# A change to a kernel

A Trainium2 kernel in Tile for eight cores. Each change is traced through the code before it is run; then its result is given, and at the end why.

## The reference

~~~python
import numpy as np
import jax
import jax.numpy as jnp
def _softmax(x, axis=-1):
    return jax.nn.softmax(x, axis=axis)
def _gelu(x):
    return jax.nn.gelu(x, approximate=True)
def _silu(x):
    return jax.nn.silu(x)
def _sigmoid(x):
    return jax.nn.sigmoid(x)
def _layernorm(x, axis=-1, eps=1e-05):
    m = jnp.mean(x, axis=axis, keepdims=True)
    v = jnp.var(x, axis=axis, keepdims=True)
    return (x - m) / jnp.sqrt(v + eps)
def _scatter_add(tgt, idx, src, axis=0):
    return tgt.at[idx].add(src)
def _segment_sum(src, seg, n):
    return jax.ops.segment_sum(src, seg, n)
kernel_name = 'mk_adj_resnorm_d2_adj_r2_0a1044'
def setup_float32(seed: int=0):
    np.random.seed(seed)
    _w = jnp.asarray
    def _rec_inputs():
        import jax
        import jax.numpy as jnp
        _gk = jax.random.key(0)
        x = -0.000125 + 0.9999 * jax.random.normal(jax.random.fold_in(_gk, 1), (128, 128, 128), jnp.float32)
        _w = (1.0 + jnp.arange(128, dtype=jnp.float32)) ** (-0.5)
        _w = _w / _w.mean()
        _pij = jnp.clip(0.03125 * _w[:, None] * _w[None, :], 0.0, 1.0)
        _a = jax.random.uniform(jax.random.fold_in(_gk, 2), (128, 128)) < _pij
        _a = jnp.logical_or(_a, jnp.swapaxes(_a, -1, -2))
        _a = jnp.logical_or(_a, jnp.eye(128, dtype=bool))
        _af = _a.astype(jnp.float32)
        _af = _af * jax.random.uniform(jax.random.fold_in(_gk, 3), (128, 128), jnp.float32, 0.05, 0.000488281)
        adj = _af
        return (x, adj)
    x, adj = _rec_inputs()
    def _L0_gnn_setup():
        import jax, jax.numpy as jnp
        import numpy as np
        B, T, D, H = (64, 1024, 128, 128)
        MAX_SKIP = 4
        def _lstm_last(Wih, Whh, bih, bhh, xs):
            N, _, Hd = xs.shape
            bias = bih + bhh
            def step(carry, x_t):
                h, c = carry
                g = x_t @ Wih.T + h @ Whh.T + bias
                i, f, gg, o = jnp.split(g, 4, axis=-1)
                c = jax.nn.sigmoid(f) * c + jax.nn.sigmoid(i) * jnp.tanh(gg)
                h = jax.nn.sigmoid(o) * jnp.tanh(c)
                return ((h, c), None)
            init = (jnp.zeros((N, Hd), xs.dtype), jnp.zeros((N, Hd), xs.dtype))
            (h_last, _), _ = jax.lax.scan(step, init, jnp.swapaxes(xs, 0, 1))
            return h_last
        key = jax.random.key(0)
        ks = jax.random.split(key, 8)
        s = 0.05
        x = jax.random.normal(ks[0], (B, T, D), jnp.float32)
        adj = jax.random.uniform(ks[1], (T, T), jnp.float32) / T
        Wg0 = jax.random.normal(ks[2], (D, H), jnp.float32) * s
        bg0 = jnp.zeros((H,), jnp.float32)
        Wg1 = jax.random.normal(ks[3], (H, H), jnp.float32) * s
        bg1 = jnp.zeros((H,), jnp.float32)
        Wih = jax.random.normal(ks[4], (MAX_SKIP, 4 * H, H), jnp.float32) * s
        Whh = jax.random.normal(ks[5], (MAX_SKIP, 4 * H, H), jnp.float32) * s
        bih = jax.random.normal(ks[6], (MAX_SKIP, 4 * H), jnp.float32) * s
        bhh = jax.random.normal(ks[7], (MAX_SKIP, 4 * H), jnp.float32) * s
        return dict(x=x, adj=adj, Wg0=Wg0, bg0=bg0, Wg1=Wg1, bg1=bg1, Wih=Wih, Whh=Whh, bih=bih, bhh=bhh)
    _L0_gnn_all = _L0_gnn_setup()
    _L0_gnn_in = {k: v for k, v in _L0_gnn_all.items() if k in ('Wg0', 'bg0', 'Wg1', 'bg1', 'Wih', 'Whh', 'bih', 'bhh')}
    del _L0_gnn_all
    def _L1_gnn_setup():
        import jax, jax.numpy as jnp
        import numpy as np
        B, J, F_IN, F_OUT = (8192, 17, 128, 128)
        key = jax.random.key(0)
        k1, k2, k3, k4 = jax.random.split(key, 4)
        gain = 1.414
        bound = gain * np.sqrt(6.0 / (F_IN + F_OUT))
        W = jax.random.uniform(k2, (3, F_IN, F_OUT), dtype=jnp.float32, minval=-bound, maxval=bound)
        stdv = 1.0 / np.sqrt(F_OUT)
        bias = jax.random.uniform(k4, (F_OUT,), dtype=jnp.float32, minval=-stdv, maxval=stdv)
        return {'x': jax.random.normal(k1, (B, J, F_IN), dtype=jnp.float32), 'W': W, 'adj': jax.random.uniform(k3, (J, J), dtype=jnp.float32), 'bias': bias}
    _L1_gnn_all = _L1_gnn_setup()
    _L1_gnn_in = {k: v for k, v in _L1_gnn_all.items() if k in ('W', 'bias')}
    del _L1_gnn_all
    return {'x': x, 'adj': adj, 'L0_gnn_Wg0': _L0_gnn_in['Wg0'], 'L0_gnn_bg0': _L0_gnn_in['bg0'], 'L0_gnn_Wg1': _L0_gnn_in['Wg1'], 'L0_gnn_bg1': _L0_gnn_in['bg1'], 'L0_gnn_Wih': _L0_gnn_in['Wih'], 'L0_gnn_Whh': _L0_gnn_in['Whh'], 'L0_gnn_bih': _L0_gnn_in['bih'], 'L0_gnn_bhh': _L0_gnn_in['bhh'], 'L1_gnn_W': _L1_gnn_in['W'], 'L1_gnn_bias': _L1_gnn_in['bias']}
def reference_float32(x, adj, L0_gnn_Wg0, L0_gnn_bg0, L0_gnn_Wg1, L0_gnn_bg1, L0_gnn_Wih, L0_gnn_Whh, L0_gnn_bih, L0_gnn_bhh, L1_gnn_W, L1_gnn_bias):
    import jax
    import jax.numpy as jnp
    def _L0_gnn_ref(x, adj, Wg0, bg0, Wg1, bg1, Wih, Whh, bih, bhh):
        import jax, jax.numpy as jnp
        import numpy as np
        B, T, D, H = (64, 1024, 128, 128)
        MAX_SKIP = 4
        def _lstm_last(Wih, Whh, bih, bhh, xs):
            N, _, Hd = xs.shape
            bias = bih + bhh
            def step(carry, x_t):
                h, c = carry
                g = x_t @ Wih.T + h @ Whh.T + bias
                i, f, gg, o = jnp.split(g, 4, axis=-1)
                c = jax.nn.sigmoid(f) * c + jax.nn.sigmoid(i) * jnp.tanh(gg)
                h = jax.nn.sigmoid(o) * jnp.tanh(c)
                return ((h, c), None)
            init = (jnp.zeros((N, Hd), xs.dtype), jnp.zeros((N, Hd), xs.dtype))
            (h_last, _), _ = jax.lax.scan(step, init, jnp.swapaxes(xs, 0, 1))
            return h_last
        h = jax.nn.relu(jnp.einsum('ts,bsh->bth', adj, x @ Wg0 + bg0))
        h = jax.nn.relu(jnp.einsum('ts,bsh->bth', adj, h @ Wg1 + bg1))
        Bv, Tv, Hd = h.shape
        for p in range(1, MAX_SKIP + 1):
            nw = Tv // p
            wins = h[:, :nw * p, :].reshape(Bv * nw, p, Hd)
            last = _lstm_last(Wih[p - 1], Whh[p - 1], bih[p - 1], bhh[p - 1], wins)
            idx = jnp.arange(nw) * p + (p - 1)
            h = h.at[:, idx, :].set(last.reshape(Bv, nw, Hd))
        return h
    def _L1_gnn_ref(x, W, adj, bias):
        import jax, jax.numpy as jnp
        import numpy as np
        B, J, F_IN, F_OUT = (8192, 17, 128, 128)
        adj_0 = jnp.diag(jnp.diagonal(adj))
        adj_1 = jnp.triu(adj, k=1)
        adj_2 = jnp.tril(adj, k=-1)
        h = jnp.einsum('bjf,kfo->kbjo', x, W)
        out = jnp.einsum('ij,bjo->bio', adj_0, h[0]) + jnp.einsum('ij,bjo->bio', adj_1, h[1]) + jnp.einsum('ij,bjo->bio', adj_2, h[2])
        return out + bias[None, None, :]
    x = _layernorm(x + _L0_gnn_ref(x, adj, L0_gnn_Wg0, L0_gnn_bg0, L0_gnn_Wg1, L0_gnn_bg1, L0_gnn_Wih, L0_gnn_Whh, L0_gnn_bih, L0_gnn_bhh), axis=-1)
    x = _layernorm(x + _L1_gnn_ref(x, L1_gnn_W, adj, L1_gnn_bias), axis=-1)
    return x
_drawn_inputs = setup_float32
def setup_float32(seed=0):
    import zlib
    import numpy as np
    out = dict(_drawn_inputs(seed))
    spreads = {'L0_gnn_bg0': (0.0, 0.8), 'L0_gnn_bg1': (0.0, 0.8)}
    factors = {'L0_gnn_Wg0': 8.0,
     'L0_gnn_Wg1': 8.0,
     'L0_gnn_Wih': 8.0,
     'L0_gnn_Whh': 8.0,
     'L0_gnn_bih': 2.76,
     'L0_gnn_bhh': 2.811}
    for name, (base, spread) in spreads.items():
        noise = np.random.default_rng([zlib.crc32(name.encode()), seed]).standard_normal(out[name].shape)
        drawn = base * np.exp(spread * noise) if base else spread * noise
        out[name] = jnp.asarray(drawn.astype(out[name].dtype))
    for name, factor in factors.items():
        out[name] = (out[name] * factor).astype(out[name].dtype)
    return out
def setup_inputs():
    return {k: jnp.asarray(v).astype(jnp.bfloat16) for k, v in setup_float32(0).items()}
def reference(**inputs):
    out = reference_float32(**{k: v.astype(jnp.float32) for k, v in inputs.items()})
    return jax.tree.map(lambda v: v.astype(jnp.bfloat16), out)
~~~

## The kernel

This version passes the check below. Parts that the changes do not touch are left out, as marked.

~~~python
from contextlib import ExitStack
import concourse.bass as bass
import concourse.tile as tile
from concourse import mybir
from concourse.libnrt import (
    TRN2_NUM_CORES_PER_NODE,
    PhysicalAddress,
    get_dma_mask_from_physical,
    logical_to_physical_core_id,
)
from concourse.kernels.custom_comms.operand import DstId, remote_transfer
from concourse.masks import make_identity
BF = mybir.dt.bfloat16
F32 = mybir.dt.float32
ALU = mybir.AluOpType
ACT = mybir.ActivationFunctionType
P = 128
NB = 16
HB = 4
# ... lines 20 to 25 stand in the diff
LAT = {PE: 0.20, AC: 0.14, DV: 0.13, PO: 0.14, SP: 0.0, DM: 1.3}
class Bank:
    def __init__(self, kind="bank"):
        self.kind = kind
        self.readers = 0
        self.idx = None
        self.done = []
class Op:
    def __init__(self, impl, deps, alloc, free, off, name, at):
        self.impl, self.deps, self.alloc, self.free, self.off, self.name, self.at = impl, deps, alloc, free, off, name, at
        self.succ = []
        self.bl = 0.0
        self.end = None
        self.start = 0.0
        self.eng = None
class Sched:
# ... lines 42 to 48 stand in the diff
        for d in deps:
            d.succ.append(o)
        for b in free:
# ... lines 52 to 93 stand in the diff
                b.idx = min((v, i) for i, v in enumerate(banks[b.kind]) if v is not None)[1]
                banks[b.kind][b.idx] = None
            for b in o.free:
                b.done.append(o.end + LAT[e])
                if len(b.done) == b.readers:
                    banks[b.kind][b.idx] = max(b.done)
# ... lines 100 to 105 stand in the diff
        assert len(order) == len(self.ops)
        order.sort(key=lambda o: o.start)
        return order
    @staticmethod
    def fill(order, fn):
        res, work, busy = [], [], 0.0
        for o in order:
            if o.eng == PE:
                while o.start - busy > 0.13:
                    d = 0.11 * (2.0 if busy < COLD else 1.0)
                    if busy >= COLD:
                        used = sum(max(0.0, e - max(s, busy - 3.4)) for s, e in work)
                        if used > FILL * 3.4:
                            busy += 0.05
                            continue
                    x = Op({PE: (d, fn)}, (), (), (), 0.0, "fill", 0.0)
                    x.eng, x.start, x.end = PE, busy, busy + d
                    res.append(x)
                    work.append((x.start, x.end))
                    busy += d
                busy = max(busy, o.end)
                work.append((o.start, o.end))
# ... lines 128 to 134 stand in the diff
    return 1.04e-3 * cols + 0.066
def dvb(cols):
    return 0.52e-3 * cols + 0.068
def pol(cols):
    return 1.75e-3 * cols + 0.1
def input_shard_spec():
    return {"x": (("core_a", "core_b", "hbm"), None, None)}
def kernel(tc, ins, outs):
    nc = tc.nc
    out = outs[0]
    NH = NB // HB
    NP = NB // 2
    S = Sched({"bank": 7, "big": 40, "S": 12, "sm": 16})
    V, G, A_, T = nc.vector, nc.gpsimd, nc.scalar, nc.tensor
    with ExitStack() as es:
        cst = es.enter_context(tc.tile_pool(name="cst", bufs=1))
        pp = es.enter_context(tc.tile_pool(name="pp", bufs=1, space=bass.MemoryType.PSUM))
        psum = [pp.tile([P, 512], F32, name=f"bank{i}") for i in range(8)]
        def pb(b, *shape, dt=F32):
            ap = psum[b.idx][:]
            if dt != F32:
                ap = ap.bitcast(dt)
            n = 1
            for v in shape:
                n *= v
            ap = ap[:, 0:n]
            if len(shape) == 2:
                ap = ap.rearrange("p (a b) -> p a b", b=shape[1])
            return ap
        def ct(shape, name, dt=BF):
            return cst.tile(shape, dt, name=name)
        work = {k: [ct([P, n], f"{k}{i}") for i in range(S.pools[k])] for k, n in (("big", 512), ("S", 768), ("sm", 256))}
        every = [ct([P, 8, 2 * P], f"every{h}") for h in range(NP)]
        adj_sb = ct([P, P], "adj_sb")
        x_sb = [ct([P, HB, P], f"x{h}") for h in range(NH)]
        wg0, wg1 = ct([P, P], "wg0"), ct([P, P], "wg1")
        bg0, bg1 = ct([P, P], "bg0"), ct([P, P], "bg1")
        brow = ct([P, 4, P], "brow")
        w1, b1 = ct([P, 3, P], "w1"), ct([1, P], "b1")
        V.memset(bg0[:], 0.0)
        G.memset(brow[:], 0.0)
        wst = {}
        ld = {}
        clock = [1.3]
        def load(eng, key, dst, src, dur):
            eng.dma_start(out=dst, in_=src)
            clock[0] += dur
            ld[key] = S.add({SP: (0.0, None)}, at=clock[0] + 1.0, name=f"ld{key}")
        def xsrc(h):
            return ins["x"][h * HB:(h + 1) * HB].rearrange("b t f -> t b f")
        def wload(eng, nm, p):
            t = ct([P, 4, P], f"st{nm}{p}")
            load(eng, (nm, p), t[:], ins["L0_gnn_" + nm][p].rearrange("(g r) f -> r g f", r=P), 0.73)
# ... lines 188 to 190 left out
        load(nc.sync, "wg0", wg0[:], ins["L0_gnn_Wg0"][:, :], 0.19)
        load(nc.scalar, "bg0", bg0[0:2, :], ins["L0_gnn_bg0"][:].partition_broadcast(2), 0.01)
        load(nc.sync, ("x", 1), x_sb[1][:], xsrc(1), 0.73)
        load(nc.scalar, "wg1", wg1[:], ins["L0_gnn_Wg1"][:, :], 0.19)
        load(nc.scalar, "bg1", bg1[:], ins["L0_gnn_bg1"][:].partition_broadcast(P), 0.19)
        wload(nc.sync, "Wih", 0)
        for j, nm in enumerate(("bih", "bhh")):
            load(nc.sync, nm, brow[4 * j:4 * j + 4], ins["L0_gnn_" + nm].rearrange("p (g r) -> g p r", r=P), 0.03)
        load(nc.sync, ("x", 2), x_sb[2][:], xsrc(2), 0.73)
        wload(nc.sync, "Wih", 1)
        wload(nc.sync, "Whh", 1)
        load(nc.sync, ("x", 3), x_sb[3][:], xsrc(3), 0.73)
        for p in (2, 3):
            wload(nc.sync, "Wih", p)
            wload(nc.sync, "Whh", p)
        load(nc.sync, "w1", w1[:], ins["L1_gnn_W"].rearrange("k f o -> f k o"), 0.55)
        load(nc.sync, "b1", b1[:], ins["L1_gnn_bias"][:].unsqueeze(0), 0.01)
        warm = ct([P, 512], "warm")
        V.memset(warm[:], 0.0)
        wa = ct([P, 1], "wa")
        A_.activation(wa[:], warm[:, 0:1], ACT.Sigmoid)
# ... lines 212 to 216 left out
        V.memset(ones[:], 1.0)
        cc = es.enter_context(tc.collective(
            replica_groups=[list(range(8))], shared_outs=[e[:] for e in every], sems=NP))
        def simple(eng, dur, fn, deps=(), **kw):
            return S.add({eng: (dur, fn)}, deps, **kw)
        def evac(cols, fa, fd, deps, bank, dd=None, name="evac"):
            return S.add({AC: (act(cols), fa), DV: (dvp(cols) if dd is None else dd, fd)}, deps, free=[bank], name=name)
        b = Bank()
        adjT = ct([P, P], "adjT")
        o = simple(PE, 0.11, lambda b=b: T.transpose(pb(b, P, dt=BF), adj_sb[:], ident[:]), [ld["adj"]], alloc=[b],
                   name="adjT", at=2.1)
        o_adjT = evac(P, lambda b=b: A_.copy(adjT[:], pb(b, P, dt=BF)), lambda b=b: V.tensor_copy(adjT[:], pb(b, P, dt=BF)),
                      [o], b, 0.14)
        rs = ct([P, HB, P], "rs")
# ... lines 231 to 233 left out
        o = simple(PE, 0.1, lambda b=b: T.matmul(pb(b, P)[0:2], lhsT=ones[:, 0:2], rhs=adjT[:], start=True, stop=True),
                   [o_adjT], alloc=[b], name="rs")
        o = simple(DV, 0.2, lambda b=b: V.tensor_copy(rhi[:], pb(b, P)[0:2]), [o], name="rhi")
        o_rs = simple(DV, 0.66, lambda b=b: V.scalar_tensor_tensor(
            out=rs[0:2], in0=rhi[:].unsqueeze(1).to_broadcast([2, HB, P]), scalar=negp[:, 0:1],
            in1=pb(b, P)[0:2].unsqueeze(1).to_broadcast([2, HB, P]), op0=ALU.mult, op1=ALU.add),
            [o], free=[b], name="rs2")
        sel = ct([P, 4], "sel")
        oh = ct([P, 4, 256], "oh")
        biasT = ct([P, 4, 4], "biasT", F32)
        o_sel = simple(PO, 0.15, lambda: G.tensor_add(sel[:], ident[:, 0:4], ident[:, 4:8]), at=2.5, name="sel")
        o_oh = None
        for k, gate in enumerate((1, 0, 3, 2)):
            o_oh = simple(PO, 0.4, lambda k=k, gate=gate: G.tensor_copy(
                oh[:, k, :], sel[:, gate:gate + 1].to_broadcast([P, 256])), [o_sel, o_oh], name="oh")
        b = Bank()
        def f(b=b):
            for p in range(4):
                T.matmul(pb(b, 4, 4)[:, p, :], lhsT=brow[:, p, :], rhs=sel[:], start=True, stop=True)
        pbias = Bank()
        def f(b=pbias):
            v = pb(b, 4, 4)
            for p in range(4):
                T.matmul(v[:, p, :], lhsT=brow[:, p, :], rhs=sel[:], start=True, stop=True)
        o = simple(PE, 0.1, f, [o_sel, ld["bih"], ld["bhh"]], alloc=[pbias], name="biasT")
        o_bias = simple(DV, 0.1, lambda: V.tensor_copy(biasT[:], pb(pbias, 4, 4)), [o], free=[pbias], name="biasT")
        wT, o_w = {}, {}
        for (nm, p), t in wst.items():
            wt = ct([P, 4, P], f"T{nm}{p}")
            b = Bank()
            def f(b=b, t=t):
                v = pb(b, 4, P, dt=BF)
                for g in range(4):
                    T.transpose(v[:, g, :], t[:, g, :], ident[:])
            o = simple(PE, mm(4, P), f, [ld[nm, p]], alloc=[b], at=2.1, name=f"tr{nm}{p}")
            o_w[nm, p] = evac(512, lambda b=b, wt=wt: A_.copy(wt[:], pb(b, 4, P, dt=BF)),
                              lambda b=b, wt=wt: V.tensor_copy(wt[:], pb(b, 4, P, dt=BF)), [o], b, 0.335, name=f"ev{nm}{p}")
            wT[nm, p] = wt
        xc = [ct([P, HB, P], f"xc{h}") for h in range(NH)]
        o_xc = []
        for h in range(NH):
            src, prev, w = x_sb[h], ld["x", h], P
            while w > 1:
                w //= 2
                dst = ct([P, HB, w], f"sx{h}_{w}", F32)
                prev = simple(PO, 0.18 + 1.75e-3 * HB * w, lambda src=src, dst=dst, w=w: G.tensor_add(
                    dst[:], src[:, :, 0:w], src[:, :, w:2 * w]), [prev], name="sx")
                src = dst
            mx = ct([P, HB], f"mx{h}", F32)
            prev = simple(PO, 0.2, lambda src=src, mx=mx: G.tensor_scalar(
                out=mx[:], in0=src[:, :, 0], scalar1=1.0 / P, scalar2=None, op0=ALU.mult), [prev], name="mx")
            o_xc.append(simple(PO, 1.0, lambda h=h, mx=mx: G.tensor_sub(
                xc[h][:], x_sb[h][:], mx[:].unsqueeze(2).to_broadcast([P, HB, P])), [prev], name="xc"))
# ... lines 287 to 297 left out
        o_late = [simple(PO, 0.05, lambda: G.memset(mhalf[:], -0.5), at=2.5)]
        o_late.append(simple(PO, 0.5, lambda: G.tensor_scalar(out=cen[:], in0=ident[:], scalar1=-1.0 / P, scalar2=None,
                                                              op0=ALU.add), at=2.5))
        o = simple(PO, 0.35, lambda: G.memset(ez[:], 0.0), at=2.5)
        for j in range(2):
            o = simple(PO, 0.18, lambda j=j: G.tensor_copy(ez[:, j, 64:128],
                                                           ident[:].rearrange("p (m j) -> p j m", j=2)[:, j, :]), [o])
        o_late.append(o)
        o_ar = []
        for k, (op, sg_) in enumerate(((ALU.is_equal, 1), (ALU.is_gt, 1), (ALU.is_gt, -1))):
            o = simple(PO, 0.24, lambda k=k, op=op, sg_=sg_: G.affine_select(
                out=am[:, k, :], in_=adjT[:], pattern=[[-sg_, P]], compare_op=op, fill=0.0, base=0,
                channel_multiplier=sg_), [o_adjT])
            o_ar.append(simple(PO, 0.24, lambda k=k: G.tensor_copy(
                ar[:, k], am[:, k, :].rearrange("p (m j) -> p j m", j=2)), [o]))
        ws, wm = ct([P, 3], "ws", F32), ct([P, 3], "wm", F32)
        bs, bm = ct([1, 1], "bs", F32), ct([1, 1], "bm", F32)
        o = simple(DV, 0.47, lambda: V.reduce_sum(ws[:], w1[:], axis=mybir.AxisListType.X), [ld["w1"]])
        o = simple(DV, 0.07, lambda: V.tensor_scalar_mul(wm[:], ws[:], 1.0 / P), [o])
        o_late.append(simple(PO, 0.8, lambda: G.tensor_sub(wc[:], w1[:], wm[:].unsqueeze(2).to_broadcast([P, 3, P])), [o]))
        o = simple(DV, 0.2, lambda: V.reduce_sum(bs[:], b1[:], axis=mybir.AxisListType.X), [ld["b1"]])
        o = simple(DV, 0.07, lambda: V.tensor_scalar_mul(bm[:], bs[:], 1.0 / P), [o])
        o_late.append(simple(DV, 0.3, lambda: V.tensor_scalar(
# ... lines 321 to 357 stand in the diff
        def cell(g, p, xin, o_x, hprev, o_h, cprev, o_c, hout, n, nb, hfree=None, halloc=()):
            first = hprev is None
            at_, oa = {}, {}
            for gate in ((0, 2, 3) if first else (1, 0, 2, 3)):
                bk = Bank()
                t = Work("big")
                def f1(bk=bk, gate=gate):
                    T.matmul(pb(bk, 512)[:, 0:n], lhsT=wT["Wih", p][:, gate, :], rhs=xin, start=True, stop=first)
                def f2(bk=bk, gate=gate):
                    T.matmul(pb(bk, 512)[:, 0:n], lhsT=wT["Whh", p][:, gate, :], rhs=hprev(), start=False, stop=True)
                def f3(bk=bk, gate=gate, t=t):
                    A_.activation(t()[:, 0:n], pb(bk, 512)[:, 0:n], ACT.Tanh if gate == 2 else ACT.Sigmoid,
                                  bias=biasT[:, p, gate:gate + 1])
                o = simple(PE, mm(1, n), f1, [o_w["Wih", p]] + o_x, alloc=[bk], name=f"x{p}")
                if not first:
                    o = simple(PE, mm(1, n), f2, [o, o_w["Whh", p], o_h], free=[hfree], name=f"h{p}")
                oa[gate] = simple(AC, act(n, ptr=True), f3, [o, o_bias], alloc=[t], free=[bk], name=f"a{p}{gate}")
                at_[gate] = t
            c, th = Work("big"), Work("big")
            if first:
                oc = simple(DV, dvb(n), lambda: V.tensor_mul(c()[:, 0:n], at_[0]()[:, 0:n], at_[2]()[:, 0:n]),
                            [oa[0], oa[2]], alloc=[c], free=[at_[0], at_[2]], name="c")
            else:
                u, v = Work("big"), Work("big")
                ou = simple(PO, pol(n), lambda: G.tensor_mul(u()[:, 0:n], at_[1]()[:, 0:n], cprev()[:, 0:n]),
                            [oa[1], o_c], alloc=[u], free=[at_[1], cprev], name="u")
                ov = simple(DV, dvb(n), lambda: V.tensor_mul(v()[:, 0:n], at_[0]()[:, 0:n], at_[2]()[:, 0:n]),
                            [oa[0], oa[2]], alloc=[v], free=[at_[0], at_[2]], name="v")
                oc = simple(DV, dvb(n), lambda: V.tensor_add(c()[:, 0:n], u()[:, 0:n], v()[:, 0:n]), [ou, ov], alloc=[c],
                            free=[u, v], name="c")
            ot = simple(AC, act(n, ps=False), lambda: A_.activation(th()[:, 0:n], c()[:, 0:n], ACT.Tanh), [oc], alloc=[th],
                        free=[c], name="th")
            oh_ = simple(DV, dvb(n), lambda: V.tensor_mul(
                hout(), at_[3]()[:, 0:n].rearrange("p (b w) -> p b w", b=nb),
                th()[:, 0:n].rearrange("p (b w) -> p b w", b=nb)), [ot, oa[3]], alloc=halloc, free=[at_[3], th], name="h")
            return c, oc, oh_
        def cellm(hh, p, xin, o_x, hprev, o_h, cg, o_c, hout, nw, hfree, halloc):
            n = HB * nw
            first = hprev is None
            s0 = 1 if first else 0
            split = 4 if 4 * n <= 512 else 3 if 3 * n <= 512 else 2
            bks = [Bank()] if split == 4 else [Bank(), Bank()]
            order = [(k, gate) for k, gate in enumerate((1, 0, 3, 2)) if k >= s0]
            def gv(lo, hi):
                b, o = (0, 0) if hi <= split else (1, split)
# ... lines 403 to 419 stand in the diff
            ga = [cg] if first else []
            def sv(lo, hi):
                return s_()[:, lo * n:hi * n].rearrange("p (k n) -> p k n", n=n)
            def cv(t):
                return t()[:, 0:2 * n].rearrange("p (k n) -> p k n", n=n)
            def sig(lo, hi, **kw):
                return simple(AC, act((hi - lo) * n), lambda: A_.activation(sv(lo, hi), gv(lo, hi), ACT.Sigmoid), [o],
                              free=[bks[0 if hi <= split else 1]], name=f"S{p}", **kw)
            if split == 2:
                o1 = sig(s0, 2, alloc=[s_])
# ... lines 430 to 439 stand in the diff
                            alloc=[cn], free=[s_, cg], name="c")
            else:
                o3 = simple(DV, dvb(2 * n), lambda: V.tensor_mul(cv(uv), sv(0, 2), cv(cg)), [o1, o2, o_c],
                            alloc=[uv], free=[s_, cg], name="uv")
                oc = simple(DV, dvb(n), lambda: V.tensor_add(cv(cn)[:, 0, :], cv(uv)[:, 0, :], cv(uv)[:, 1, :]), [o3],
                            alloc=[cn], free=[uv], name="c")
            ot = simple(AC, act(n, ps=False), lambda: A_.activation(th()[:, 0:n], cv(cn)[:, 0, :], ACT.Tanh), [oc],
                        alloc=[th], free=[cn], name="th")
            oh_ = simple(DV, dvb(n), lambda: V.tensor_mul(
                hout(), s_()[:, 2 * n:3 * n].rearrange("p (b w) -> p b w", b=HB),
                th()[:, 0:n].rearrange("p (b w) -> p b w", b=HB)), [ot, o1b], alloc=halloc, free=[s_, th], name="h")
# ... lines 451 to 457 stand in the diff
            nw = P // s
            win = H[g][:, HB * (hh % 2):HB * (hh % 2 + 1), 0:nw * s].rearrange("p b (w s) -> p b w s", s=s)
            hp, oh_, oc = None, None, None
            cg = Work("big")
            hw = None
            for k in range(s):
                if k == s - 1:
                    ho = lambda k=k: win[:, :, :, k]
                    ht = None
                else:
                    ht = Work("sm")
                    ho = lambda ht=ht: ht()[:, 0:HB * nw].rearrange("p (b w) -> p b w", b=HB)
                cg, oc, oh_ = cellm(hh, p, win[:, :, :, k], [o], hp, oh_, cg, oc, ho, nw, hw, [ht] if ht else [])
                hp, hw = ho, ht
            return oh_
        def rstd(bk, dep, nm):
# ... lines 474 to 476 left out
            for b in range(2):
                def fd(b=b):
                    V.bn_stats(out=stt[:, b, :], in_=pb(bk, 2, P)[:, b, :])
                    V.bn_aggr(out=mv[:, b, :], in_=stt[:, b, :])
                def fa(b=b):
                    A_.activation(junk[:, b, :], pb(bk, 2, P)[:, b, :], ACT.Square, scale=float(P) ** -0.5,
                                  accum_out=mv[:, b, 1:2])
                os_.append(S.add({DV: (0.34, fd), AC: (0.25, fa)}, [dep], name="bn"))
            o = simple(DV, 0.07, lambda: V.tensor_scalar(out=ve[:], in0=mv[:, :, 1], scalar1=EPS, scalar2=None, op0=ALU.add),
                       os_, name="ve")
            return r, simple(PO, 0.67, lambda: G.tensor_tensor(out=r[:], in0=ve[:], in1=mhalf[:], op=ALU.pow),
                             [o, o_late[0]], name="pow")
        def scaled(dst, bk, r, deps, nm):
            def fd():
                V.tensor_mul(dst[:], pb(bk, 2, P), r[:].unsqueeze(2).to_broadcast([P, 2, P]))
            def fa():
                for b in range(2):
                    A_.activation(dst[:, b, :], pb(bk, 2, P)[:, b, :], ACT.Copy, scale=r[:, b:b + 1])
            return S.add({DV: (dvp(256), fd), AC: (0.5, fa)}, deps, free=[bk], name=nm)
        junk = ct([P, 2, P], "junk")
        def fin(pi, o_h):
            hh, a = divmod(pi, 2)
            g, h = divmod(hh, 2)
            bs_ = 2 * a
            bk = Bank()
            def f1():
                T.matmul(pb(bk, 256), lhsT=ident[:], rhs=xc[hh][:, bs_:bs_ + 2, :].rearrange("p b f -> p (b f)"),
                         start=True, stop=False, skip_group_check=True)
                for b in range(2):
                    T.matmul(pb(bk, 2, P)[:, b, :], lhsT=H[g][:, h * HB + bs_ + b, :], rhs=cen[:], start=False,
                             stop=(b == 1), skip_group_check=True)
            o = simple(PE, mm(1, 256) + mm(2, 128), f1, [o_h, o_xc[hh]] + o_late[:2], alloc=[bk], name="F1")
            r, o2 = rstd(bk, o, f"a{pi}")
            x1 = ct([P, 2, P], f"xn{pi}")
            o_x1 = scaled(x1, bk, r, [o, o2], "x1")
            q = ct([P, 6, 2, 64], f"q{pi}")
            oq = []
            for b in range(2):
                bq = Bank()
                o = simple(PE, mm(1, 384), lambda b=b, bq=bq: T.matmul(
                    pb(bq, 384), lhsT=x1[:, b, :], rhs=ar[:].rearrange("p k j m -> p (k j m)"), start=True, stop=True),
                    [o_x1] + o_ar, alloc=[bq], name="Q")
                oq.append(evac(384, lambda b=b, bq=bq: A_.copy(q[:, :, b, :], pb(bq, 6, 64)),
                               lambda b=b, bq=bq: V.tensor_copy(q[:, :, b, :], pb(bq, 6, 64)), [o], bq, name="qe"))
            bo = Bank()
            def f2():
                T.matmul(pb(bo, 256), lhsT=one0[:], rhs=b1r[:].rearrange("p j o -> p (j o)"), start=True, stop=False,
                         skip_group_check=True)
                for j in range(2):
                    v = pb(bo, 2, P)[:, j, :]
                    T.matmul(v, lhsT=ez[:, j, 64:192], rhs=x1[:, 0, :], start=False, stop=False, skip_group_check=True)
                    T.matmul(v, lhsT=ez[:, j, 0:128], rhs=x1[:, 1, :], start=False, stop=False, skip_group_check=True)
            def f3():
                for j in range(2):
                    v = pb(bo, 2, P)[:, j, :]
                    for k in range(3):
                        T.matmul(v, lhsT=q[:, 2 * k + j, :, :].rearrange("p b m -> p (b m)"), rhs=wc[:, k, :], start=False,
                                 stop=(k == 2), skip_group_check=True)
            o = simple(PE, mm(1, 256) + mm(4, 128), f2, [o_x1] + o_late, alloc=[bo], name="R")
            o = simple(PE, mm(6, 128), f3, [o] + oq, name="O")
            r2, o2 = rstd(bo, o, f"b{pi}")
            ob = ct([P, 2, P], f"ob{pi}")
            o = scaled(ob, bo, r2, [o, o2], "ob")
            def f4():
                for arm in tc.SwitchCoreId([mybir.EngineType.Pool, mybir.EngineType.SP], n=ARMS):
# ... lines 542 to 544 left out
                    mask = get_dma_mask_from_physical(src, dst)
                    pa = PhysicalAddress.from_phys(dst)
                    cc.remote_dma_fused([remote_transfer(
                        dst_ids=[DstId(rid=arm.pa.rid, pnc=pa.pnc)], dma_engine_mask=mask,
                        remote_sem=cc.sems[pi].sem, src=ob[:].rearrange("p b f -> p (b f)"), dst=every[pi][:, rank, :])])
                    if rank == 0:
                        peers = [logical_to_physical_core_id(arm.logical + r, arm.node_id_4, trn_type="TRN2")
                                 for r in range(8)]
                        total = sum(get_dma_mask_from_physical(c, dst).bit_count() for c in peers)
                        cc.wait_inc(cc.sems[pi], total, acquire=[every[pi][:]])
                        to = out.rearrange("(r n b) (m j) f -> n (b m) r (j f)", r=8, b=2, j=2)[pi]
                        nc.sync.dma_start(out=to, in_=every[pi][:])
            o = simple(PO, 0.1, f4, [o], name="send")
# ... lines 558 to 571 stand in the diff
                fn = o.impl[o.eng][1]
                if fn is not None:
                    fn()
~~~

## The check

Each version is built for the chip and then run in the instruction-level simulator with its race detector on. The run must end, and the outputs must be finite and agree with the reference within bounds. A version can fail by a data race, a semaphore race, a deadlock, NaN or inf, wrong values, a read of memory that it has not written, or a refusal by the build. The simulator fills memory that was never written with NaN and refuses most reads of bytes that still belong to an earlier tile. Tile gives a tile its slot at its first write; tiles of one tag take their slots in the order in which the code first writes them, while other ready work may be reordered; a deadlock over slots is found when the kernel is built. The race detector takes semaphore waits and drains, with what follows from them, as order. Queue order serves between TensorE's matmuls and transposes, except in the row-tile case below; on another engine it does not order a compute instruction's write after an earlier compute instruction's read, whatever the distance. It also counts as data races, when nothing orders them, two engines on one PSUM bank and 32-partition quadrant, reads included; two matmuls from different row tiles of one tiling mode into one bank and quadrant; and two Pool instructions in which different Q7 cores both read or both write the same 16 partitions, the cores being counted from each operand's start partition. A wait on an engine's compute instruction covers its earlier compute instructions. Most reads of SBUF or PSUM bytes last written under another tensor's name are refused, padding included.

## Change 1, to the kernel above

~~~diff
--- before.py
+++ after.py
@@ -20,6 +20,9 @@
 EPS = 1e-5
 PE, AC, DV, PO, SP, DM = "PE", "ACT", "DVE", "POOL", "SP", "DMA"
 OFF = (2.4, 7.7, 4.2, -1.0)
+SOFF = {}
+PTR = {1: (2, 3), 2: (), 3: ()}
+PARTS = (2, 2, 1, 1)
 COLD = 5.0
 FILL = 0.6
 ARMS = 512
@@ -42,7 +45,7 @@
     def __init__(self, pools):
         self.ops = []
         self.pools = pools
-        self.off = 0.0
+        self.off = None
     def add(self, impl, deps=(), alloc=(), free=(), name="", at=0.0, off=None):
         deps = [d for d in deps if d is not None]
         o = Op(impl, deps, alloc, free, self.off if off is None else off, name, at)
@@ -52,42 +55,42 @@
             b.readers += 1
         self.ops.append(o)
         return o
-    def solve(self):
+    def solve(self, off):
+        for o in self.ops:
+            o.end = None
+            o.rdy = o.at
+            for b in o.alloc:
+                b.idx, b.done = None, []
         for o in reversed(self.ops):
             dur = min(v[0] for v in o.impl.values())
             o.bl = dur + max([0.15 + s.bl for s in o.succ], default=0.0)
+        for o in self.ops:
+            o.pr = o.bl + off(o.off)
         free_at = {e: 0.0 for e in (PE, AC, DV, PO, SP, DM)}
         banks = {k: [0.0] * n for k, n in self.pools.items()}
         wait = {o: len(o.deps) for o in self.ops}
         pend = [o for o in self.ops if not o.deps]
+        INF = float("inf")
         order = []
         while pend:
-            best = {}
+            avail = {k: sorted(b for b in v if b is not None) for k, v in banks.items()}
+            best, first = {}, {}
             for o in pend:
-                t0 = o.at
-                for k in {b.kind for b in o.alloc}:
-                    av = sorted(b for b in banks[k] if b is not None)
-                    need = sum(b.kind == k for b in o.alloc)
-                    t0 = max(t0, av[need - 1]) if len(av) >= need else None
-                    if t0 is None:
-                        break
-                if t0 is None:
-                    continue
-                cand = None
+                t0 = o.rdy
+                if o.alloc:
+                    av = avail[o.alloc[0].kind]
+                    if len(av) < len(o.alloc):
+                        continue
+                    t0 = max(t0, av[len(o.alloc) - 1])
+                end = INF
                 for e, (dur, _) in o.impl.items():
-                    t = max([t0, free_at[e]] + [d.end + (LAT[d.eng] if d.eng != e or e in (DV, AC, PO) else 0.0)
-                                                for d in o.deps])
-                    if cand is None or t + dur < cand[0]:
-                        cand = (t + dur, t, e)
-                _, t, e = cand
-                best.setdefault(e, []).append((t, o))
-            pick = None
-            for e, lst in best.items():
-                tmin = min(t for t, _ in lst)
-                t, o = max(((t, o) for t, o in lst if t <= tmin + 0.03), key=lambda v: v[1].bl + v[1].off)
-                if pick is None or t < pick[0]:
-                    pick = (t, e, o)
-            t, e, o = pick
+                    te = max(t0, free_at[e])
+                    if te + dur < end:
+                        end, t, e_ = te + dur, te, e
+                best.setdefault(e_, []).append((t, o))
+                first[e_] = min(first.get(e_, INF), t)
+            e = min(first, key=first.get)
+            t, o = max(((t, o) for t, o in best[e] if t <= first[e] + 0.03), key=lambda v: v[1].pr)
             o.eng, o.start, o.end = e, t, t + o.impl[e][0] * (2.0 if e == PE and t < COLD else 1.0)
             free_at[e] = o.end
             for b in o.alloc:
@@ -100,6 +103,7 @@
             pend.remove(o)
             for n in o.succ:
                 wait[n] -= 1
+                n.rdy = max(n.rdy, o.end + (0.0 if e == PE and PE in n.impl else LAT[e]))
                 if not wait[n]:
                     pend.append(n)
             order.append(o)
@@ -128,7 +132,7 @@
             res.append(o)
         return res
 def mm(n, cols):
-    return n * (0.417e-3 * cols + 0.003)
+    return n * (0.513e-3 * cols + 0.003)
 def act(cols, ps=True, ptr=False):
     return 0.833e-3 * cols + (0.05 if ps else 0.093) + (0.093 if ptr else 0)
 def dvp(cols):
@@ -321,37 +325,45 @@
             out=b1r[0:1], in0=b1[:].unsqueeze(1).to_broadcast([1, 2, P]), scalar1=bm[:, 0:1], scalar2=None,
             op0=ALU.subtract), [o]))
         H = [ct([P, 2 * HB, P], f"H{g}") for g in range(2)]
-        def gnn(hh):
+        def gnn(hh, parts):
             g, h = divmod(hh, 2)
             xs = x_sb[hh]
-            bk = [Bank() for _ in range(4)]
             xa, h1, y1 = [ct([P, HB, P], f"{n}{hh}") for n in ("xa", "h1", "y1")]
-            def f():
-                for b in range(HB):
-                    T.matmul(pb(bk[0], HB, P)[:, b, :], lhsT=xs[:, b, :], rhs=adjT[:], start=True, stop=True)
-            o = simple(PE, mm(4, P), f, [ld["x", hh], o_adjT], alloc=[bk[0]], name="xa")
-            o = evac(512, lambda: A_.copy(xa[:], pb(bk[0], HB, P)), lambda: V.tensor_copy(xa[:], pb(bk[0], HB, P)),
-                     [o], bk[0])
-            def f():
-                T.matmul(pb(bk[1], 512), lhsT=wg0[:], rhs=xa[:].rearrange("p b t -> p (b t)"), start=True, stop=False)
-                T.matmul(pb(bk[1], 512), lhsT=bg0[:], rhs=rs[:].rearrange("p b t -> p (b t)"), start=False, stop=True)
-            o = simple(PE, mm(2, 512), f, [o, o_rs, ld["wg0"], ld["bg0"]], alloc=[bk[1]], name="h1")
-            o = evac(512, lambda: A_.activation(h1[:], pb(bk[1], HB, P), ACT.Relu),
-                     lambda: V.tensor_scalar_max(h1[:], pb(bk[1], HB, P), 0.0), [o], bk[1])
-            def f():
-                for b in range(HB):
-                    T.matmul(pb(bk[2], HB, P)[:, b, :], lhsT=h1[:, b, :], rhs=wg1[:], start=True, stop=True)
-            o = simple(PE, mm(4, P), f, [o, ld["wg1"]], alloc=[bk[2]], name="y1")
-            o = simple(DV, dvp(512), lambda: V.tensor_add(y1[:], pb(bk[2], HB, P),
-                                                          bg1[:].unsqueeze(1).to_broadcast([P, HB, P])),
-                       [o, ld["bg1"]], free=[bk[2]], name="y1")
-            def f():
-                for b in range(HB):
-                    T.matmul(pb(bk[3], HB, P)[:, b, :], lhsT=y1[:, b, :], rhs=adjT[:], start=True, stop=True)
-            o = simple(PE, mm(4, P), f, [o], alloc=[bk[3]], name="H")
-            hd = H[g][:, h * HB:(h + 1) * HB, :]
-            return evac(512, lambda: A_.activation(hd, pb(bk[3], HB, P), ACT.Relu),
-                        lambda: V.tensor_scalar_max(hd, pb(bk[3], HB, P), 0.0), [o], bk[3])
+            nb = HB // parts
+            n = nb * P
+            res = []
+            def v2(t, c):
+                return t[:, c * nb:(c + 1) * nb, :]
+            for c in range(parts):
+                bk = [Bank() for _ in range(4)]
+                bb = range(c * nb, (c + 1) * nb)
+                def f(bk=bk, bb=bb):
+                    for i, b in enumerate(bb):
+                        T.matmul(pb(bk[0], nb, P)[:, i, :], lhsT=xs[:, b, :], rhs=adjT[:], start=True, stop=True)
+                o = simple(PE, mm(nb, P), f, [ld["x", hh], o_adjT], alloc=[bk[0]], name="xa")
+                o = evac(n, lambda bk=bk, c=c: A_.copy(v2(xa, c), pb(bk[0], nb, P)),
+                         lambda bk=bk, c=c: V.tensor_copy(v2(xa, c), pb(bk[0], nb, P)), [o], bk[0])
+                def f(bk=bk, c=c):
+                    T.matmul(pb(bk[1], nb, P), lhsT=wg0[:], rhs=v2(xa, c), start=True, stop=False)
+                    T.matmul(pb(bk[1], nb, P), lhsT=bg0[:], rhs=v2(rs, c), start=False, stop=True)
+                o = simple(PE, mm(2, n), f, [o, o_rs, ld["wg0"], ld["bg0"]], alloc=[bk[1]], name="h1")
+                o = evac(n, lambda bk=bk, c=c: A_.activation(v2(h1, c), pb(bk[1], nb, P), ACT.Relu),
+                         lambda bk=bk, c=c: V.tensor_scalar_max(v2(h1, c), pb(bk[1], nb, P), 0.0), [o], bk[1])
+                def f(bk=bk, bb=bb):
+                    for i, b in enumerate(bb):
+                        T.matmul(pb(bk[2], nb, P)[:, i, :], lhsT=h1[:, b, :], rhs=wg1[:], start=True, stop=True)
+                o = simple(PE, mm(nb, P), f, [o, ld["wg1"]], alloc=[bk[2]], name="y1")
+                o = simple(DV, dvp(n), lambda bk=bk, c=c: V.tensor_add(
+                    v2(y1, c), pb(bk[2], nb, P), bg1[:].unsqueeze(1).to_broadcast([P, nb, P])),
+                    [o, ld["bg1"]], free=[bk[2]], name="y1")
+                def f(bk=bk, bb=bb):
+                    for i, b in enumerate(bb):
+                        T.matmul(pb(bk[3], nb, P)[:, i, :], lhsT=y1[:, b, :], rhs=adjT[:], start=True, stop=True)
+                o = simple(PE, mm(nb, P), f, [o], alloc=[bk[3]], name="H")
+                hd = H[g][:, h * HB + c * nb:h * HB + (c + 1) * nb, :]
+                res.append(evac(n, lambda bk=bk, hd=hd: A_.activation(hd, pb(bk[3], nb, P), ACT.Relu),
+                                lambda bk=bk, hd=hd: V.tensor_scalar_max(hd, pb(bk[3], nb, P), 0.0), [o], bk[3]))
+            return res
         class Work(Bank):
             def __call__(self):
                 return work[self.kind][self.idx]
@@ -403,17 +415,18 @@
                 return pb(bks[b], 512)[:, (lo - o) * n:(hi - o) * n].rearrange("p (k n) -> p k n", n=n)
             def f1():
                 for lo, hi in ((s0, split), (split, 4)):
+                    hi = min([hi] + [k for k in PTR[p] if k >= lo])
                     if lo < hi:
                         T.matmul(gv(lo, hi), lhsT=brow[:, p, :], rhs=oh[:, lo:hi, 0:n], start=True, stop=False,
                                  skip_group_check=True)
                 for k, gate in order:
-                    T.matmul(gv(k, k + 1)[:, 0, :], lhsT=wT["Wih", p][:, gate, :], rhs=xin, start=False, stop=first,
+                    T.matmul(gv(k, k + 1)[:, 0, :], lhsT=wT["Wih", p][:, gate, :], rhs=xin, start=k in PTR[p], stop=first,
                              skip_group_check=True)
             def f2():
                 for k, gate in order:
                     T.matmul(gv(k, k + 1)[:, 0, :], lhsT=wT["Whh", p][:, gate, :], rhs=hprev(), start=False, stop=True,
                              skip_group_check=True)
-            o = simple(PE, 2 * mm(len(order), n), f1, [o_w["Wih", p], o_oh] + o_x, alloc=bks, name=f"X{p}")
+            o = simple(PE, mm(2 * len(order) - len(PTR[p]), n), f1, [o_w["Wih", p], o_oh] + o_x, alloc=bks, name=f"X{p}")
             if not first:
                 o = simple(PE, mm(4, n), f2, [o, o_w["Whh", p], o_h], free=[hfree], name=f"H{p}")
             s_, cn, th, uv = Work("S"), Work("big"), Work("sm"), Work("big")
@@ -430,10 +443,14 @@
                 o1b = None
             else:
                 o1 = o1b = sig(s0, 3, alloc=[s_])
-            o2 = simple(AC, act(n), lambda: A_.activation(cv(cg)[:, 1, :], gv(3, 4)[:, 0, :], ACT.Tanh), [o], alloc=ga,
+            def kw(k):
+                return {"bias": biasT[:, p, (1, 0, 3, 2)[k]:(1, 0, 3, 2)[k] + 1]} if k in PTR[p] else {}
+            o2 = simple(AC, act(n, ptr=3 in PTR[p]), lambda: A_.activation(cv(cg)[:, 1, :], gv(3, 4)[:, 0, :], ACT.Tanh,
+                                                                           **kw(3)), [o, o_bias], alloc=ga,
                         free=[bks[-1]], name=f"g{p}")
             if split == 2:
-                o1b = S.add({AC: (act(n), lambda: A_.activation(sv(2, 3), gv(2, 3), ACT.Sigmoid))}, [o, o1],
+                o1b = S.add({AC: (act(n, ptr=2 in PTR[p]), lambda: A_.activation(
+                    sv(2, 3)[:, 0, :], gv(2, 3)[:, 0, :], ACT.Sigmoid, **kw(2)))}, [o, o1, o_bias],
                             free=[bks[1]], name=f"S{p}")
             if first:
                 oc = simple(DV, dvb(n), lambda: V.tensor_mul(cv(cn)[:, 0, :], sv(1, 2)[:, 0, :], cv(cg)[:, 1, :]), [o1, o2],
@@ -451,7 +468,7 @@
             return cn, oc, oh_
         def lstm1(hh, o):
             hs = H[hh // 2][:, HB * (hh % 2):HB * (hh % 2 + 1), :]
-            return cell(hh, 0, hs, [o], None, None, None, None, lambda: hs, 512, HB)[2]
+            return cell(hh, 0, hs, o, None, None, None, None, lambda: hs, 512, HB)[2]
         def lstm(hh, p, o):
             g = hh // 2
             s = p + 1
@@ -558,14 +575,19 @@
             o = simple(DM, 0.25, None, [o], name="bc")
             return simple(DM, 1.6, None, [o], name="st")
         for hh in range(4):
-            S.off = OFF[hh]
-            o = lstm1(hh, gnn(hh))
+            def off(stage, d=0.0):
+                S.off = (hh, stage, d)
+            off(0)
+            o = gnn(hh, PARTS[hh])
+            off(1)
+            o = lstm1(hh, o)
             for p in (1, 2, 3):
+                off(p + 1)
                 o = lstm(hh, p, o)
             for a in range(2):
-                S.off = OFF[hh] - 0.5 * a
+                off(5, -0.5 * a)
                 fin(2 * hh + a, o)
-        order = S.fill(S.solve(), lambda: T.matmul(psum[7][:, 0:256], lhsT=warm[:, 0:P], rhs=warm[:, 0:256], start=True,
+        order = S.fill(S.solve(lambda k: 0.0 if k is None else OFF[k[0]] + SOFF.get(k[:2], 0.0) + k[2]), lambda: T.matmul(psum[7][:, 0:256], lhsT=warm[:, 0:P], rhs=warm[:, 0:256], start=True,
                                                    stop=True))
         with tc.manual_schedule():
             for o in order:
~~~

### Trace

1. The hunks in order.
   - Constants: `SOFF`, `PTR = {1: (2, 3), 2: (), 3: ()}` and `PARTS = (2, 2, 1, 1)` are added.
   - `Sched.__init__`/`solve`: the priority now comes from a function `off`; op and bank state is reset at entry; ready times are kept in `o.rdy`; the test for free slots reads `avail`.
   - `mm`: a new cost per column.
   - `gnn`: split into `parts` chunks, each with its own four banks; returns a list. It touches `xa`, `h1`, `y1`, `rs` and `H[g]`.
   - `cellm.f1`: the bias matmul is shortened where a gate index is in `PTR[p]`, and the Wih matmul of such a gate gets `start=True`.
   - `cellm` activations: bias operand `biasT[:, p, gate]` for gates in `PTR[p]`, with `o_bias` added as a dependence.
   - `lstm1`: passes `o` as the list itself.
   - Main loop: `S.off` becomes a tuple, and `solve` gets a lambda.

2. Scheduler. Does `solve` still give each slot to one user at a time? `avail` is built from entries that are not None, and an op with too few entries is skipped. It tests only `o.alloc[0].kind`. Every `alloc` printed is of one kind, among them `[bk]`, `bks`, `[s_]`, `[cn]`, `[th]`, `ga`, `[uv]`, `halloc`. A slot returns only at `len(b.done) == b.readers`. `b.idx, b.done = None, []` runs once for each allocated bank before the loop. An op enters `pend` only when `wait[n]` is 0, so it starts after its dependences. `pend` empties or the `assert len(order)` fires, and a stall would need every slot held by waiting ops. That count depends on the timing and is not formed here, but the pools are unchanged.

3. Offsets. `S.off` begins as None and the lambda returns 0.0 for None. Later keys are `(hh, stage, d)`; `OFF[k[0]]` has four entries, and `SOFF.get(k[:2], 0.0)` gives 0.0. The parameter `d=0.0` serves `off(0)`, while `off(5, -0.5 * a)` keeps the former shift.

4. `gnn` with `parts = 2`: nb = 2, n = 256. Chunk 0 covers batches 0 and 1, chunk 1 covers 2 and 3. `pb(bk[0], 2, P)` is columns 0..255 of a bank, and `v2(xa, c)` is a `[P, 2, 128]` slice. With `start=True, stop=True` per batch, the second matmul clears bits only, and nothing accumulates onto the first, so the data stay. The `h1` pair writes the same 256 columns, `start=True` and then `start=False`, which accumulates. Lambdas bind `bk`, `c` and `hd` as defaults, so the loop does not rebind them. For `parts = 1`, nb = 4 and n = 512 as before. `hd` for hh = 1, c = 1 is `H[0][:, 6:8, :]`, inside 8 rows. Rows 2..127 of `rs` are filled in left-out lines, unchanged by the diff, and the former version read them too under that name. The list is used in `[o_w["Wih", p]] + o_x`, so both chunks are waited for.

5. `cellm` geometry for p = 1: s = 2, `nw` = 64, n = 4·64 = 256. 4n = 1024 and 3n = 768 exceed 512, so `split = 2` and `bks` has two banks. `gv(2, 3)` is bank 1 columns 0..255 and `gv(3, 4)` is bank 1 columns 256..511: one 2 KiB bank, all four quadrants, because M is 128. For p = 2, n = 168 and split = 3; for p = 3, n = 128 and split = 4. With `PTR` empty there, `min([hi] + [])` is `hi` and `start=k in PTR[p]` is False, as formerly.

6. Bias matmul for p = 1. For (lo, hi) = (s0, 2), the list is [2, 2, 3] and hi = 2, so bank 0 gets its bias with `start=True`, clearing its bits. For (2, 4), hi = min(4, 2, 3) = 2, `lo < hi` is false and bank 1 receives no bias matmul. Gates k = 2 and k = 3 take their bias in the activation instead, from `biasT[:, 1, 3]` and `biasT[:, 1, 2]`, matching order (1, 0, 3, 2). `biasT` is float32 in SBUF, a `[P, 1]` operand, written by `o_bias`, which both ops now wait on. The operand form is the one `cell` already uses. The shapes `sv(2, 3)[:, 0, :]` and `gv(2, 3)[:, 0, :]` are both `[P, 256]`.

7. Does the Wih pair in bank 1 keep two open groups apart? In f1 the matmuls run k = 0, 1, 2, 3. For k = 2: `start=True` on columns 0..255 clears the bits of the whole bank, writes x·Wih and sets its bits. For k = 3: `start=True` on columns 256..511 of the same bank. The Trainium skill's PSUM page states that such a first matmul clears the written bits over the entire 2 KiB bank in the quadrants written, not merely its own columns, and leaves the data. After f1, columns 0..255 hold x·Wih for the output gate with bits clear, and columns 256..511 hold their sum with bits set.

8. First step of p = 1 (`first` true, trip k = 0 of `lstm`): s0 = 1, no f2. The activations read the data only, so clear bits are harmless. Gate k = 2 plus bias is correct, and so is k = 3.

9. Second and last trip (k = 1, `first` false). f2 issues Whh matmuls with `start=False` in order k = 0, 1, 2, 3. Bank 0 had one clearing matmul over both gates, so k = 0 and k = 1 add. For k = 2 the bits of columns 0..255 are clear, so by the same page the matmul without the flag overwrites: the x·Wih term is lost and Whh·h alone remains. For k = 3 the bits are set and it adds. TensorE order between f1 and f2 is issue order, so no schedule changes this; other cells use other bank slots while these are held. `skip_group_check=True` keeps the group check from objecting on that account.

10. Does the loss reach the output? `o1b` turns columns 0..255 into the output gate, `hout()` multiplies it into `win[:, :, :, 1]`, that is odd positions of H. Weights Wih have a scale of 0.4 over 128 inputs, so the missing term is of order one. Later stages overwrite positions 2, 5, 8 and 3, 7, 11, but position 1 survives, and p = 2 and p = 3 read it as input. The result is finite through sigmoid and tanh, and goes through the residual normalisation into `out`, for all four hh and on each core.

11. Races: both readers of bank 1, `o1b` and `o2`, run on ScalarE, and the bank is freed after both. No new engine pairing is printed on a bank that is in use.

12. Forecast. Nothing printed points to an earlier refusal, race or stall. The certain fault is the second `start=True` in bank 1 at p = 1, which discards the input term of the output gate on every schedule. The run should end with finite outputs that miss the reference.

Verdict before the run: it gives wrong values (chance of passing: 4 in 100).

### Result

The version gave wrong values.

~~~text
AssertionError: relative error 9.971302e-02 > 2e-2
assert 0.09971302170858214 < 0.02
~~~

## Trying a fix

Steps 7 and 9 found it: at p = 1 the second `start=True`, for k = 3, costs gate k = 2 its input term, hence the relative error 9.971302e-02 against 2e-2. Bank 1 needs one clearing matmul, the earliest; no other printed group shares the slip.

~~~diff
--- before.py
+++ after.py
@@ -421,5 +421,5 @@
                                  skip_group_check=True)
                 for k, gate in order:
-                    T.matmul(gv(k, k + 1)[:, 0, :], lhsT=wT["Wih", p][:, gate, :], rhs=xin, start=k in PTR[p], stop=first,
+                    T.matmul(gv(k, k + 1)[:, 0, :], lhsT=wT["Wih", p][:, gate, :], rhs=xin, start=k in PTR[p][:1], stop=first,
                              skip_group_check=True)
             def f2():
~~~

`PTR[1][:1]` is `(2,)`, so k = 2 clears bank 1 and sets bits on columns 0..255. Gate k = 3 then finds clear bits on 256..511, overwrites and sets them, and both `Whh` matmuls add. Empty tuples still give False. The patch relies on k = 2 preceding k = 3, which the loop and TensorE order supply; `skip_group_check=True` is already there. A second numerical fault hidden by the first is the remaining, small risk. Chance of passing: 93 in 100.

The patched version passed the check.

The run confirms that one clearing matmul in bank 1 is enough for the check; the patched version was not run on a chip. The patch cures the fault: both `Whh` matmuls now add onto their gates' input terms. It adds no wait and keeps `PTR`, the activation bias, `PARTS` and the new scheduler. The slice `PTR[p][:1]` fits the printed table; with another table, each bank still needs exactly one clearing matmul, its earliest, whether that is a bias matmul or a Wih matmul.

## Why change 1 failed

The rule is from the Trainium skill's PSUM page: a starting matmul clears the written bits, not the data, of its whole 2 KiB bank in the quadrants written, and a later matmul without the flag overwrites where the bit is clear. Before the change one bias matmul per bank did the starting, and every Wih matmul of `cellm` had `start=False`. A chip would be harmed too: that page describes this loss as measured on trn2, with no error raised.

The trace in hindsight. The forecast was right. Steps 7 and 9 decided it, and both hold. Two clauses of step 2 are false. A stall with ops still in `pend` would leave `first` empty, so `min(first, key=first.get)` would raise before the assert is reached. Nor would a stall need every slot held: an op whose `bks` has two banks also waits when only one bank is free. The run gave values, so no such stall occurred. Step 4 rested on left-out lines for rows 2..127 of `rs`, and step 2 left the slot count unformed. The patched version keeps the scheduler, `PARTS` and the activation bias and passes, so in the simulator those doubts came to nothing.

To carry over. When accumulation groups share a PSUM bank, count the starts per 2 KiB bank and quadrant: a second start clears the first group's bits, even on disjoint columns, and a later matmul of the first group that should add then overwrites.
